# A change to a kernel

A Trainium2 kernel in raw Bass. Each change is traced through the code before it is run; then its result is given, and at the end why.

## The inputs

The reference program's inputs, by name, type and shape:

~~~text
x: float32 [32, 256, 256]
ctx_512: float32 [32, 77, 128]
L0_attn_W_theta: float32 [64, 256]
L0_attn_W_phi: float32 [64, 256]
L0_attn_W_g: float32 [256, 256]
L0_xattn_Wq: float32 [256, 1024]
L0_xattn_Wk: float32 [128, 1024]
L0_xattn_Wv: float32 [128, 1024]
L0_xattn_Wo: float32 [1024, 256]
L0_xattn_bo: float32 [256]
L0_ffn_router_indices: int32 [512, 2]
L0_ffn_routing_weights: float32 [512, 8]
L0_ffn_gate_up_proj: float32 [8, 256, 512]
L0_ffn_gate_up_proj_bias: float32 [8, 512]
L0_ffn_down_proj: float32 [8, 256, 256]
L0_ffn_down_proj_bias: float32 [8, 256]
L1_attn_Wq: float32 [256, 256]
L1_attn_Wk: float32 [256, 256]
L1_attn_Wv: float32 [256, 256]
L1_attn_Wg: float32 [256, 256]
L1_attn_Wgt: float32 [256, 16]
L1_attn_Wo: float32 [256, 256]
L1_xattn_Wq: float32 [256, 256]
L1_xattn_bq: float32 [256]
L1_xattn_Wk: float32 [128, 256]
L1_xattn_bk: float32 [256]
L1_xattn_Wv: float32 [128, 256]
L1_xattn_bv: float32 [256]
L1_ffn_gate_weight: float32 [8, 256]
L1_ffn_ln_gamma: float32 [256]
L1_ffn_ln_beta: float32 [256]
L1_ffn_wi: float32 [8, 256, 1024]
L1_ffn_wo: float32 [8, 1024, 256]
L1_ffn_conf_w1: float32 [128, 256]
L1_ffn_conf_b1: float32 [128]
L1_ffn_conf_w2: float32 [1, 128]
L1_ffn_conf_b2: float32 [1]
L1_ffn_comp_w: float32 [1, 256]
L1_ffn_comp_b: float32 [1]
~~~

## The kernel

This version passes the check below. Parts that the changes do not touch are left out, as marked.

~~~python
from contextlib import ExitStack
import concourse.bass as bass
from concourse import mybir
ALU = mybir.AluOpType
ACT = mybir.ActivationFunctionType
AX = mybir.AxisListType
F32 = mybir.dt.float32
BF16 = mybir.dt.bfloat16
I32 = mybir.dt.int32
P = 128
B, T, D = 32, 256, 256
NT = T // P
KD = D // P
LATENT = 64
def linear_attention(nc, res, ident, x_in, wthT, wphT, wgT, prefetch):
    L2 = 2 * LATENT
    with ExitStack() as ctx:
# ... lines 18 to 21 left out
        def sem(name):
            return ctx.enter_context(nc.semaphore("A_" + name))
# ... lines 24 to 37 left out
        weights, x_loaded, xn_ready, xT_done, xT_ready, tp_done, tp_ready = map(
            sem, "weights x_loaded xn_ready xT_done xT_ready tp_done tp_ready".split())
        tT_done, tT_ready, u_done, u_ready, v_done, v_ready, out_done, out_added = map(
            sem, "tT_done tT_ready u_done u_ready v_done v_ready out_done out_added".split())
# ... lines 42 to 54 left out
        def _(pool):
            def copy_x(b, i):
                if i is not None:
                    pool.wait_ge(u_done, b - 1)
                nc.gpsimd.tensor_copy(xn[:, b % 2 if i is None else i], res[:, b]).then_inc(xn_ready, 1)
# ... lines 60 to 62 left out
            with pool.Fori(1, B // 2) as j:
# ... lines 64 to 67 left out
        def _(pe):
# ... lines 69 to 74 left out
            def project(b):
                pe.wait_ge(xT_ready, b + 1)
# ... lines 77 to 120 left out
            with pe.Fori(1, B // 2 - 1) as j:
# ... lines 122 to 129 left out
        def _(act):
            def copy_x(b):
                act.wait_ge(xT_done, b + 1)
                nc.scalar.activation(xT[:], ps_xT[:], ACT.Copy).then_inc(xT_ready, 1)
# ... lines 134 to 140 left out
            def copy_v(b):
                act.wait_ge(v_done, b + 1)
                nc.scalar.activation(v[:], ps_v[:], ACT.Copy, scale=D ** -0.5).then_inc(v_ready, 1)
            copy_x(0)
            with act.Fori(0, B - 1) as b:
# ... lines 146 to 148 left out
                copy_v(b)
            copy_u(B - 1)
            copy_theta(B - 1)
            copy_v(B - 1)
        @block.vector
        def _(dve):
# ... lines 155 to 164 left out
            with dve.Fori(1, B // 2 - 1) as j:
# ... lines 166 to 182 left out
def cross_attention(nc, res, ident, half, eps, ctxT, ctx_loaded, w, w_loaded):
    H, HD, S = 16, 64, ctxT.shape[2]
# ... lines 185 to 191 left out
    GROUPS = [range(0, 3), range(3, 6), range(6, 8)]
    STEPS = [(k, g) for k in range(KD) for g in range(3)]
    NA = len(STEPS)
    with ExitStack() as ctx:
        def sb(name, shape, dt=F32):
            return ctx.enter_context(nc.sbuf_tensor("B_" + name, shape, dt))
        def psum(name, shape):
            return ctx.enter_context(nc.psum_tensor("B_" + name, shape, F32))
        wqT, wk, wv, wo, bo = (w[k] for k in ("wqT", "wk", "wv", "wo", "bo"))
        st = sb("st", [P, NT, 6])
        mv = sb("mv", [P, NT, 2])
        veps = sb("veps", [P, NT])
        rstd = sb("rstd", [P, NT])
        xn = sb("xn", [P, NT, D])
        xT = sb("xT", [P, 2, KD, T])
        ctx_k = sb("ctx_k", [P, 2, S])
        ctx_v = sb("ctx_v", [P, KB * G])
        kT = sb("kT", [P, MT, 2, S])
        xk = sb("xk", [P, 2, KD, H, S])
        v = sb("v", [P, 2, KB, HQ, HD])
        mx = sb("mx", [P, 2, 2 * HQ])
        prob = sb("prob", [P, 2, 2, HQ, KB * G])
        rsum = sb("rsum", [P, U, 2 * HQ])
        rinv = sb("rinv", [P, U, 2 * HQ])
        pT = sb("pT", [P, KB, HQ, T])
        oT = sb("oT", [P, MT, T])
        ps_s = [psum(f"ps_s{i}", [P, 2, 512]) for i in range(2)]
        ps_m = psum("ps_m", [P, 4, 512])
        def sem(name):
            return ctx.enter_context(nc.semaphore("B_" + name))
        stats, stats_seen, aggr, var_eps, rstd_ready, xn_ready, resid_ready, ctxk_ready, ctxv_ready, pads_ready, seen = map(
            sem, "stats stats_seen aggr var_eps rstd_ready xn_ready resid_ready ctxk_ready ctxv_ready pads_ready seen".split())
        s_done, av_done, xk_done, k_done, v_done, xT_done, w_done = map(
            sem, "s_done av_done xk_done k_done v_done xT_done w_done".split())
        exp_ready, pT_ready, oT_ready, xk_ready, k_ready, v_ready, xT_ready = map(
# ... lines 227 to 232 stand in the diff
            def norm_scale(b):
                pool.wait_ge(aggr, b + 1)
                nc.gpsimd.tensor_tensor(veps[:], mv[:, :, 1], eps[:], ALU.add).then_inc(var_eps, 1)
                pool.wait_ge(var_eps, b + 1)
                nc.gpsimd.tensor_tensor(rstd[:], veps[:], half[:], ALU.pow).then_inc(rstd_ready, 1)
            def keep_residual(b):
                pool.wait_ge(xn_ready, b + 1)
                for t in range(NT):
                    last = nc.gpsimd.tensor_tensor(res[:, b, t], xn[:, t], bo[:], ALU.add)
                last.then_inc(resid_ready, 1)
            def stage_keys(j, b, first=False):
                if not first:
                    pool.wait_ge(k_done, j * 3)
                    pool.sem_inc(seen)
                nc.gpsimd.tensor_copy(ctx_k[:], ctxT[:, b:b + 2] if first else ctxT[:, bass.ds(b, 2)]).then_inc(ctxk_ready, 1)
            def stage_values(b, first=False):
                if not first:
                    pool.wait_ge(v_done, b * 2)
                    pool.sem_inc(seen)
                nc.gpsimd.tensor_copy(ctx_v[:, 0:S], ctxT[:, b]).then_inc(ctxv_ready, 1)
            def batch(b, first=False):
                stage_values(b, first)
                norm_scale(b)
                keep_residual(b)
            nc.gpsimd.memset(ctx_v[:], 0.0).then_inc(pads_ready, 1)
            nc.gpsimd.memset(prob[:], 0.0).then_inc(pads_ready, 1)
            pool.wait_ge(w_loaded, 80)
            pool.wait_ge(ctx_loaded, 16)
            pool.wait_ge(pads_ready, 2)
            stage_keys(0, 0, first=True)
            batch(0, first=True)
            with pool.Fori(0, B // 2 - 1) as j:
# ... lines 265 to 269 left out
        def _(pe):
            def transpose_x(b, bank):
                pe.wait_ge(xn_ready, b + 1)
                for k in range(KD):
                    for t in range(NT):
                        last = nc.tensor.transpose(ps_m[:, bank, k * T + t * P:k * T + (t + 1) * P],
                                                   xn[:, t, k * P:(k + 1) * P], ident[:])
                last.then_inc(xT_done, 1)
            def project_k(g, bank):
                for i, m in enumerate(GROUPS[g]):
                    last = nc.tensor.matmul(ps_m[:, bank, i * 2 * S:(i + 1) * 2 * S], wk[:, m * P:(m + 1) * P],
                                            ctx_k[:].rearrange("p b s -> p (b s)"), start=True, stop=True)
                last.then_inc(k_done, 1)
            def fold_keys(n, banks):
                k, g = STEPS[n]
                for i, m in enumerate(GROUPS[g]):
                    for c in range(2):
                        rows = slice(c * HD, (c + 1) * HD)
                        last = nc.tensor.matmul(ps_m[:, banks[c], i * 2 * S:(i + 1) * 2 * S], wqT[rows, m, k * P:(k + 1) * P],
                                                kT[rows, m].rearrange("p b s -> p (b s)"), start=True, stop=True)
                last.then_inc(xk_done, 1)
            def project_v(kb, bank, col, last):
                for q in range(Q):
                    mm = nc.tensor.matmul(ps_m[q * G:(q + 1) * G, bank, col:col + HQ * HD], ctx_v[:, kb * G:(kb + 1) * G],
# ... lines 294 to 296 left out
            def project_values(b, bank0, bank1, free0, free1):
                pe.wait_ge(ctxv_ready, b + 1)
                free0()
                project_v(0, bank0, 0, False)
                project_v(1, bank0, HQ * HD, True)
                free1()
                project_v(2, bank1, 0, True)
            def scores(u, par):
                for g in range(2):
                    for k in range(KD):
                        for q in range(Q):
                            last = nc.tensor.matmul(
                                ps_s[u % 2][q * G:(q + 1) * G, g, 0:HQ * S], xT[:, par, k, (2 * u + g) * G:(2 * u + g + 1) * G],
                                xk[:, par, k].rearrange("p (r q c) s -> p q r (c s)", r=2, q=Q)[:, q],
                                start=k == 0, stop=k == KD - 1)
                last.then_inc(s_done, 1)
            def values(b, par):
                pe.wait_ge(pT_ready, b * U + U)
                pe.wait_ge(v_ready, b * 2 + 2)
                for r in range(2):
                    for kb in range(KB):
                        for q in range(Q):
                            rows = slice(q * G, (q + 1) * G)
                            for c in range(2):
                                last = nc.tensor.matmul(ps_m[c * HD:(c + 1) * HD, q, r * T:(r + 1) * T], v[rows, par, kb, 2 * r + c],
                                                        pT[rows, kb, 2 * r + c], start=kb == 0, stop=kb == KB - 1)
                last.then_inc(av_done, 1)
            def project_out(b, t, bank):
                pe.wait_ge(oT_ready, b * 2 + 2)
                for m in range(MT):
                    last = nc.tensor.matmul(ps_m[:, bank, 0:D], oT[:, m, t * P:(t + 1) * P], wo[:, m],
                                            start=m == 0, stop=m == MT - 1)
                last.then_inc(w_done, 1)
            def nothing():
                pass
            def even(b, j, prev, more):
# ... lines 333 to 355 stand in the diff
                scores(1, 1)
                pe.wait_ge(v_ready, nb * 2 + 2)
                if more:
                    pe.wait_ge(k_ready, j * 3 + 6)
                values(b, 0)
            def odd(b, j, more):
# ... lines 362 to 380 stand in the diff
                    pe.wait_ge(v_ready, nb * 2 + 2)
                    fold_keys(4, (0, 1))
# ... lines 383 to 389 stand in the diff
                else:
                    pe.wait_ge(res_ready, b * 2)
                values(b, 1)
            pe.wait_ge(w_loaded, 80)
            pe.wait_ge(ctxk_ready, 1)
            for g in range(3):
                project_k(g, g)
            transpose_x(0, 3)
            pe.wait_ge(k_ready, 3)
            pe.wait_ge(xT_ready, 1)
            for n in range(NA):
# ... lines 401 to 408 stand in the diff
            even(0, 0, False, True)
            odd(1, 0, True)
            with pe.Fori(1, B // 2 - 1) as j:
                even(j * 2, j, True, True)
                odd(j * 2 + 1, j, True)
            even(B - 2, B // 2 - 1, True, False)
            odd(B - 1, B // 2 - 1, False)
            project_out(B - 1, 0, 0)
            project_out(B - 1, 1, 1)
        @block.scalar
        def _(act):
            def exponential(b, u):
                p = prob[:, u % 2].rearrange("p g h k -> p (g h) k")[:, :, 0:S]
                act.wait_ge(sub_ready, b * U + u + 1)
                nc.scalar.activation(p, p, ACT.Exp, scale=HD ** -0.5).then_inc(exp_ready, 1)
            def copy_k(j, g, bank):
                ms = GROUPS[g]
                act.wait_ge(k_done, j * 3 + (g + 1))
                nc.scalar.activation(kT[:, ms[0]:ms[-1] + 1].rearrange("p m b s -> p (m b s)"), ps_m[:, bank, 0:len(ms) * 2 * S],
                                     ACT.Copy).then_inc(k_ready, 1)
            def copy_folded(j, n, banks):
# ... lines 430 to 436 stand in the diff
                last.then_inc(xk_ready, 1)
            def copy_x(b, par, bank):
                act.wait_ge(xT_done, b + 1)
                nc.scalar.activation(xT[:, par].rearrange("p k t -> p (k t)"), ps_m[:, bank], ACT.Copy).then_inc(xT_ready, 1)
            def copy_v(b, par, bank0, bank1):
                act.wait_ge(v_done, b * 2 + 1)
                nc.scalar.activation(v[:, par, 0:2].rearrange("p a h d -> p (a h d)"), ps_m[:, bank0], ACT.Copy).then_inc(v_ready, 1)
                act.wait_ge(v_done, b * 2 + 2)
                nc.scalar.activation(v[:, par, 2].rearrange("p h d -> p (h d)"), ps_m[:, bank1, 0:HQ * HD], ACT.Copy)\
                    .then_inc(v_ready, 1)
            def copy_oT(b):
                act.wait_ge(av_done, b + 1)
                for r in range(2):
                    nc.scalar.activation(oT[:, 4 * r:4 * r + 4], ps_m[:, :, r * T:(r + 1) * T], ACT.Copy).then_inc(oT_ready, 1)
            def even(b, j, prev, more):
                nb = b + 1
                if prev:
                    copy_oT(b - 1)
                exponential(b, 1)
                exponential(b, 2)
                exponential(b, 3)
# ... lines 458 to 480 stand in the diff
                    copy_folded(j + 1, 5, (2, 3))
                    exponential(nb, 0)
            for g in range(3):
                copy_k(0, g, g)
            copy_x(0, 0, 3)
            for n in range(NA):
                copy_folded(0, n, (n % 2 * 2, n % 2 * 2 + 1))
            copy_v(0, 0, 0, 1)
            exponential(0, 0)
            even(0, 0, False, True)
            odd(1, 0, True)
            with act.Fori(1, B // 2 - 1) as j:
                even(j * 2, j, True, True)
                odd(j * 2 + 1, j, True)
            even(B - 2, B // 2 - 1, True, False)
            odd(B - 1, B // 2 - 1, False)
            copy_oT(B - 1)
        @block.vector
        def _(dve):
            def norm_stats(b):
                for t in range(NT):
                    last = nc.vector.bn_stats(st[:, t], res[:, b, t])
                last.then_inc(stats, 1)
                dve.wait_ge(stats, b + 1)
                dve.sem_inc(stats_seen)
                for t in range(NT):
                    last = nc.vector.bn_aggr(mv[:, t], st[:, t])
                last.then_inc(aggr, 1)
            def norm_apply(b):
                dve.wait_ge(rstd_ready, b + 1)
                dve.wait_ge(xT_done, b)
                dve.wait_ge(resid_ready, b)
                for t in range(NT):
                    last = nc.vector.tensor_scalar(xn[:, t], res[:, b, t], mv[:, t, 0:1], rstd[:, t:t + 1],
                                                   ALU.subtract, ALU.mult)
                last.then_inc(xn_ready, 1)
            def shift(b, u):
                sc = ps_s[u % 2][:, :, 0:HQ * S].rearrange("p g (h k) -> p g h k", k=S)
                m = mx[:, u % 2].rearrange("p (g h) -> p g h", g=2)
                dve.wait_ge(s_done, b * U + u + 1)
                nc.vector.tensor_reduce(m, sc, AX.X, ALU.max).then_inc(max_ready, 1)
                dve.wait_ge(max_ready, b * U + u + 1)
                nc.vector.tensor_tensor(prob[:, u % 2, :, :, 0:S], sc, m.unsqueeze(3).to_broadcast([P, 2, HQ, S]),
                                        ALU.subtract).then_inc(sub_ready, 1)
            def normalise(b, u, first=False):
                p = prob[:, u % 2].rearrange("p g h k -> p (g h) k")[:, :, 0:S]
                dve.wait_ge(exp_ready, b * U + u + 1)
                nc.vector.tensor_reduce(rsum[:, u], p, AX.X, ALU.add).then_inc(sum_ready, 1)
                dve.wait_ge(sum_ready, b * U + u + 1)
                nc.vector.reciprocal(rinv[:, u], rsum[:, u]).then_inc(inv_ready, 1)
                dve.wait_ge(inv_ready, b * U + u + 1)
                nc.vector.tensor_tensor(p, p, rinv[:, u].unsqueeze(2).to_broadcast([P, 2 * HQ, S]), ALU.mult).then_inc(prob_ready, 1)
                dve.wait_ge(prob_ready, b * U + u + 1)
                if not first:
                    dve.wait_ge(av_done, b)
                for g in range(2):
                    tok = slice((2 * u + g) * G, (2 * u + g + 1) * G)
                    last = nc.vector.transpose(pT[:, :, :, tok].rearrange("p a h j -> p h a j"),
                                               prob[:, u % 2, g].rearrange("p h (a j) -> p h a j", j=G))
                last.then_inc(pT_ready, 1)
# ... lines 541 to 547 stand in the diff
                shift(b, 2)
                if more:
                    norm_stats(nb)
                shift(b, 3)
                if more:
                    norm_apply(nb)
                normalise(b, 2, first)
                if not first:
                    dve.wait_ge(resid_ready, b)
# ... lines 557 to 573 stand in the diff
                add_out(B - 1, t)
def expert_ffn(nc, res, ident, half, idx_d, rw_d, wgu_d, bgu_d, wdn_d, bdn_d, prefetch):
    E, NTOK = wgu_d.shape[0], idx_d.shape[0]
    TI = NTOK // P
    NB = NTOK // T
    with ExitStack() as ctx:
        def sb(name, shape, dt=F32):
            return ctx.enter_context(nc.sbuf_tensor("C_" + name, shape, dt))
        def psum(name, shape):
            return ctx.enter_context(nc.psum_tensor("C_" + name, shape, F32))
        idx = sb("idx", [P, TI, 2], I32)
        idxf = sb("idxf", [P, TI, 2])
        rw = sb("rw", [P, TI, E])
        expert_no = sb("expert_no", [P, E])
        hit = sb("hit", [P, 2, TI, E])
        hits = sb("hits", [P, TI, E])
        coef = sb("coef", [P, TI, E])
        coefT = sb("coefT", [E, TI, P])
        bdn = sb("bdn", [E, D])
        bgu = sb("bgu", [P, E, 2 * KD])
        wgu = sb("wgu", [P, 2, KD, 2 * D])
        wdn = sb("wdn", [P, 2, KD, D])
        st = sb("st", [P, TI, 6])
        mv = sb("mv", [P, TI, 2])
        veps = sb("veps", [P, TI])
        rstd = sb("rstd", [P, TI])
        xn = sb("xn", [P, TI, D])
        xT = sb("xT", [P, KD, NTOK])
        gate = sb("gate", [P, KD, NTOK])
# ... lines 603 to 607 left out
        def sem(name):
            return ctx.enter_context(nc.semaphore("C_" + name))
        in_loaded, gu_loaded0, gu_loaded1, dn_loaded0, dn_loaded1, step, stats, aggr, var_eps, rstd_ready, xn_ready = map(
            sem, "in_loaded gu_loaded0 gu_loaded1 dn_loaded0 dn_loaded1 step stats aggr var_eps rstd_ready xn_ready".split())
        xT_done, xT_ready, coef_ready, cT_done, cT_ready, bias_done, acc_init = map(
            sem, "xT_done xT_ready coef_ready cT_done cT_ready bias_done acc_init".split())
        h_done, h_read, sig_ready, inter_step, inter_ready, d_done, d_read = map(
            sem, "h_done h_read sig_ready inter_step inter_ready d_done d_read".split())
# ... lines 616 to 618 left out
        def _(sp):
# ... lines 620 to 639 left out
            with sp.Fori(0, E // 2 - 2) as j:
# ... lines 641 to 657 left out
        def _(pe):
# ... lines 659 to 671 left out
            pe.wait_ge(xT_ready, 1)
# ... lines 673 to 695 left out
            with pe.Fori(0, E // 2 - 1) as j:
# ... lines 697 to 707 left out
        def _(act):
# ... lines 709 to 711 left out
            last.then_inc(xT_ready, 1)
            act.wait_ge(cT_done, 1)
            nc.scalar.activation(coefT[:], ps_h[2][0:E].rearrange("e (t p) -> e t p", p=P), ACT.Copy).then_inc(cT_ready, 1)
            with act.Fori(0, E) as e:
# ... lines 716 to 718 left out
        def _(dve):
# ... lines 720 to 772 left out
            with dve.Fori(0, E - 1) as e:
# ... lines 774 to 799 left out
def gated_retention(nc, res, ident, half, eps, w, w_loaded, prefetch):
    H, HD, U = RET_H, RET_D, RET_U
    HT = H // 2
    with ExitStack() as ctx:
# ... lines 804 to 807 left out
        wqk, wvg, wgt, wo, upto, after, head_mask, block_mask, sel, nsel = (w[k] for k in (
            "wqk", "wvg", "wgt", "wo",
            "upto",
            "after",
            "head_mask",
            "block_mask",
# ... lines 814 to 868 left out
        def sem(name):
            return ctx.enter_context(nc.semaphore("D_" + name))
        set_ready, stats, seen, aggr, var_eps, rstd_ready, xn_ready, resid_ready = map(
            sem, "set_ready stats seen aggr var_eps rstd_ready xn_ready resid_ready".split())
        xT_done, qk_done, vg_done, z_done, bc_done, bcT_done, qkT_done, qdT_done = map(
            sem, "xT_done qk_done vg_done z_done bc_done bcT_done qkT_done qdT_done".split())
        e_done, s_done, st_done, av_done, o_done, yT_done, w_done = map(
            sem, "e_done s_done st_done av_done o_done yT_done w_done".split())
        xT_ready, qk_raw, vg_raw, ssq_ready, ze_ready, zl_ready, dec_ready, qkT_ready, qdT_ready = map(
            sem, "xT_ready qk_raw vg_raw ssq_ready ze_ready zl_ready dec_ready qkT_ready qdT_ready".split())
        exp_ready, oT_ready, osq_ready, o_ready, eg_ready, yT_ready, norm_step = map(
            sem, "exp_ready oT_ready osq_ready o_ready eg_ready yT_ready norm_step".split())
        z_step, z_ready, ld_ready, f_step, f_ready, qk_ready, v_ready, att_raw, state_ready, oss_ready = map(
            sem, "z_step z_ready ld_ready f_step f_ready qk_ready v_ready att_raw state_ready oss_ready".split())
        y_step, y_ready, sg_step, sg_ready, res_ready = map(sem, "y_step y_ready sg_step sg_ready res_ready".split())
        msq_ready, rms_ready, kqd_ready, att_ready, oms_ready, orms_ready = map(
            sem, "msq_ready rms_ready kqd_ready att_ready oms_ready orms_ready".split())
        block = ctx.enter_context(nc.Block())
        def steps(engine, body):
            body(0, prev=False, nxt=True, nxt2=True)
            with engine.Fori(1, B - 2) as b:
                body(b, prev=True, nxt=True, nxt2=True)
            body(B - 2, prev=True, nxt=True, nxt2=False)
            body(B - 1, prev=True, nxt=False, nxt2=False)
# ... lines 893 to 897 left out
        def _(pool):
# ... lines 899 to 945 left out
            def body(b, prev, nxt, nxt2):
                causal(b, 0)
                if prev:
                    out_scale(b - 1)
                if nxt2:
                    norm_scale(b + 2, True)
                causal(b, 1)
                if nxt2:
                    keep_residual(b + 2)
                causal(b, 2)
                if nxt:
                    qkv_scale(b + 1)
                causal(b, 3)
                if nxt:
                    pool.wait_ge(st_done, b + 1)
                    decayed(b + 1)
# ... lines 962 to 974 left out
        def _(pe):
# ... lines 976 to 982 left out
            def project(b, t, w, bank, done):
                for k in range(KD):
                    last = nc.tensor.matmul(ps_f[bank][:], xT[:, k, t * P:(t + 1) * P], w[:, k], start=k == 0, stop=k == KD - 1)
# ... lines 986 to 1000 left out
            def transpose_qk(b, c, bank):
                pe.wait_ge(qk_ready, b + 1)
                for w in range(2):
                    for hf in range(2):
                        last = nc.tensor.transpose(ps_f[bank][:, (w * 2 + hf) * P:(w * 2 + hf + 1) * P],
# ... lines 1006 to 1012 left out
            def exponents(b, n):
                c, r = n // 2, n % 2
                for bank in range(2):
                    pl = r * HT + bank * 4
                    nc.tensor.matmul(ps_e[:, bank], F[:, c], nsel[:, pl:pl + 4], start=True, stop=False)
                    for i in range(4):
                        last = nc.tensor.matmul(ps_e[:, bank, i * P:(i + 1) * P], sel[:, pl + i], F[:, c], start=False, stop=i == 3)
                last.then_inc(e_done, 1)
            def products(b, n):
                c, r = n // 2, n % 2
                for bank in range(2):
                    rows = slice(32 * (2 * r + bank), 32 * (2 * r + bank) + 32)
                    for hf in range(2):
                        last = nc.tensor.matmul(ps_s[:, bank, hf * T:(hf + 1) * T], kT[rows, c, hf],
                                                q2T[rows, c, hf].rearrange("p e i -> p (e i)"), start=True, stop=True)
                last.then_inc(s_done, 1)
            def values(b, n):
                c, r = n // 2, n % 2
                pe.wait_ge(att_ready, b * U + n + 1)
                for e in range(2):
                    for hf in range(2):
                        for bank in range(2):
                            pair = hf * 4 + 2 * r + bank
                            rows = slice(32 * (2 * hf + bank), 32 * (2 * hf + bank) + 32)
                            last = nc.tensor.matmul(ps_oT[rows, r, c * P:(c + 1) * P],
                                                    v[:, c, pair].rearrange("p a d -> p (a d)")[:, e * HD:e * HD + 32],
                                                    att[:, n % 2, bank * 4 + hf * 2 + e],
# ... lines 1040 to 1052 left out
            def transpose_o(b):
                pe.wait_ge(oT_ready, b + 1)
# ... lines 1055 to 1066 left out
            def project_out(b):
                pe.wait_ge(yT_ready, b + 1)
                for t in range(NT):
                    for k in range(KD):
                        last = nc.tensor.matmul(ps_f[0][:, t * D:(t + 1) * D], yT[:, k, t * P:(t + 1) * P], wo[:, k],
                                                start=k == 0, stop=k == KD - 1)
                last.then_inc(w_done, 1)
            def body(b, prev, nxt, nxt2):
# ... lines 1075 to 1081 left out
                if prev:
# ... lines 1083 to 1086 left out
                if nxt:
                    pe.wait_ge(xT_ready, nb + 1)
# ... lines 1089 to 1094 left out
                if prev:
# ... lines 1096 to 1099 left out
                if prev:
                    pe.wait_ge(oT_ready, b)
# ... lines 1102 to 1114 left out
                if prev:
# ... lines 1116 to 1122 left out
                if prev:
                    project_out(b - 1)
                values(b, 2)
                pe.wait_ge(kqd_ready, b + 1)
                if prev:
                    pe.wait_ge(res_ready, b)
# ... lines 1129 to 1143 left out
            pe.wait_ge(xT_ready, 1)
# ... lines 1145 to 1160 left out
            project_out(B - 1)
        @block.scalar
        def _(act):
# ... lines 1164 to 1166 left out
            def copy_x(b):
                act.wait_ge(xT_done, b + 1)
                nc.scalar.activation(xT[:].rearrange("p k t -> p (k t)"), ps_f[0][:], ACT.Copy).then_inc(xT_ready, 1)
# ... lines 1170 to 1191 left out
            def copy_qkT(b, c, bank):
                act.wait_ge(qkT_done, b * 2 + c + 1)
                ps = ps_f[bank][:].rearrange("p (w f i) -> p w f i", w=2, f=2)
# ... lines 1195 to 1200 left out
            def copy_oT(b):
                act.wait_ge(av_done, b * U + U)
                nc.scalar.activation(oT[:], ps_oT[:], ACT.Copy).then_inc(oT_ready, 1)
# ... lines 1204 to 1213 left out
            def body(b, prev, nxt, nxt2):
                nb = b + 1
                if prev:
                    copy_oT(b - 1)
                exponential(b, 0)
                if nxt:
                    copy_x(nb)
                if prev:
                    out_squares(b - 1)
                    copy_o(b - 1)
                exponential(b, 1)
                act.wait_ge(vg_raw, b * 2 + 2)
                gate_exp(b)
                if nxt:
                    act.wait_ge(kqd_ready, b + 1)
                    copy_qk(nb, 0)
                    squares_qk(nb, 0)
                    copy_qk(nb, 1)
                    softplus(nb)
                act.wait_ge(att_raw, b * U + 1)
                exponential(b, 2)
                if nxt:
                    squares_qk(nb, 1)
                    act.wait_ge(sg_ready, b + 1)
                    copy_vg(nb, 0)
                    squares_v(nb, 0)
                    copy_vg(nb, 1)
                    squares_v(nb, 1)
                    border_decay(nb)
                if prev:
                    copy_y(b - 1)
                act.wait_ge(att_raw, b * U + 2)
                exponential(b, 3)
                if nxt:
                    copy_qkT(nb, 0, 1)
                    copy_qkT(nb, 1, 0)
                    copy_qdT(nb)
# ... lines 1251 to 1269 left out
        def _(dve):
# ... lines 1271 to 1350 left out
            def add_out(b):
                dve.wait_ge(resid_ready, b + 1)
                dve.wait_ge(w_done, b + 1)
                nc.vector.tensor_tensor(res[:, b], res[:, b], ps_f[0][:].rearrange("p (t d) -> p t d", t=NT), ALU.add)\
                    .then_inc(res_ready, 1)
            def body(b, prev, nxt, nxt2):
                nb = b + 1
                attend(b, 0)
                if prev:
                    out_sums(b - 1)
                if nxt2:
                    norm_stats(b + 2)
                silu_inverse(b)
                attend(b, 1)
                if nxt:
                    gate_parts(nb)
                if prev:
                    gated_out(b - 1)
                    dve.wait_ge(y_ready, b)
                silu_gate(b)
                if nxt:
                    log_decay(nb)
                dve.wait_ge(av_done, b * U + 1)
                attend(b, 2)
                if nxt2:
                    norm_apply(b + 2)
                if nxt:
                    scale_qk(nb)
                dve.wait_ge(av_done, b * U + 2)
                attend(b, 3)
                if prev:
                    add_out(b - 1)
                copy_state(b)
                if nxt:
                    dve.wait_ge(e_done, b * U + 4)
                    split_sums(nb)
                    dve.wait_ge(av_done, b * U + 4)
                    scale_v(nb)
# ... lines 1389 to 1402 left out
def single_attention_weights(nc, ctx, S):
    shapes = {"bq": [P, KD], "bk": [P, KD], "wqT": [P, KD, D], "wk": [P, D], "wv": [P, D], "bv": [S, D]}
    w = {k: ctx.enter_context(nc.sbuf_tensor("E_" + k, shape, F32)) for k, shape in shapes.items()}
    return w, ctx.enter_context(nc.semaphore("E_w_loaded"))
def load_single_attention_weights(sp, nc, w, w_loaded, i):
# ... lines 1408 to 1413 left out
    S = w["bv"].shape[0]
    sp.dma_start(w["bv"][:], i["L1_xattn_bv"].rearrange("(a n) -> a n", a=1).partition_broadcast(S)).then_inc(w_loaded, 16)
def cross_attention_and_tokens(nc, res, ident, ctxT, w, w_loaded, logits, gammaT, betaT, gateT, x5_d, out):
    S = ctxT.shape[2]
# ... lines 1418 to 1420 left out
    with ExitStack() as ctx:
# ... lines 1422 to 1425 left out
        def sem(name):
            return ctx.enter_context(nc.semaphore("E_" + name))
# ... lines 1428 to 1443 left out
        ctx_cur = sb("ctx_cur", [P, S])
        kT = sb("kT", [P, KD, S])
        kq = sb("kq", [P, KD, S])
        v = sb("v", [S, D])
        nmx = sb("nmx", [P, NT])
        prob = sb("prob", [P, NT, S])
        rsum = sb("rsum", [P, NT])
        rinv = sb("rinv", [P, NT])
        pT = sb("pT", [S, NT, P])
# ... lines 1453 to 1463 left out
        k_out, kq_out, s_out = (x[:, 0:2 * S].rearrange("p (k s) -> p k s", k=2) for x in (ps_k, ps_kq, ps_s))
        l_out = ps_k[:, 256:256 + NT * E].rearrange("p (t e) -> p t e", t=NT)
        set_ready, bias_ready, stats, seen, aggr, var_eps, rstd_ready, xn_ready, resid_ready, ctx_ready = map(
            sem, "set_ready bias_ready stats seen aggr var_eps rstd_ready xn_ready resid_ready ctx_ready".split())
        xT_done, k_done, kq_done, v_done, s_done, pT_done, o_done, nT_done, l_done = map(
            sem, "xT_done k_done kq_done v_done s_done pT_done o_done nT_done l_done".split())
        xT_ready, k_ready, kq_ready, v_ready, max_ready, exp_ready, pT_ready, inv_ready, res_ready = map(
            sem, "xT_ready k_ready kq_ready v_ready max_ready exp_ready pT_ready inv_ready res_ready".split())
        scale_step, scale_ready, n5_ready, x5_ready, tok_ready, l_ready, x5_out, fin_out = map(
            sem, "scale_step scale_ready n5_ready x5_ready tok_ready l_ready x5_out fin_out".split())
        block = ctx.enter_context(nc.Block())
        def steps(engine, body):
# ... lines 1476 to 1479 left out
            with engine.Fori(3, B - 2) as b:
# ... lines 1481 to 1518 left out
            def body(b, att, nxt, nxt2, sums, x5, tok):
                if nxt2:
                    stage_context(b + 2)
                if nxt2 or sums:
                    norm_scale(b + 2, 0 if nxt2 else 1, 2 if sums else 1)
                if sums:
                    x5_scales(b - 1, b + 2)
                if nxt2:
                    keep_residual(b + 2)
# ... lines 1528 to 1539 left out
        def _(pe):
# ... lines 1541 to 1557 left out
            def project_v(b):
                pe.wait_ge(v_ready, b)
                nc.tensor.matmul(ps_v[0:S, 0:D], ctx_cur[:], wv[:], start=True, stop=True).then_inc(v_done, 1)
            def scores(b):
                pe.wait_ge(xT_ready, b + 1)
# ... lines 1563 to 1569 left out
            def transpose_probs(b):
                pe.wait_ge(exp_ready, b * NT + NT)
                for t in range(NT):
                    last = nc.tensor.transpose(ps_p[0:S, t * P:(t + 1) * P], prob[:, t], ident[:])
                last.then_inc(pT_done, 1)
            def values(b):
                pe.wait_ge(pT_ready, b + 1)
                pe.wait_ge(v_ready, b + 1)
                pe.wait_ge(res_ready, b * NT)
# ... lines 1579 to 1593 left out
            def body(b, att, nxt, nxt2, sums, x5, tok):
                if att:
                    scores(b)
                if tok:
                    pe.wait_ge(l_ready, b - 3)
                if nxt:
                    project_k(b + 1)
                if tok:
                    transpose_n5(b - 3)
                if nxt:
                    transpose_x(b + 1)
                    project_v(b + 1)
                if att:
                    transpose_probs(b)
                if nxt:
                    fold_q(b + 1)
                if tok:
                    route_logits(b - 3)
                if att:
                    values(b)
# ... lines 1614 to 1621 left out
        def _(act):
            def copy_x(b):
                act.wait_ge(xT_done, b + 1)
                nc.scalar.activation(xT[:], ps_x[:], ACT.Copy).then_inc(xT_ready, 1)
# ... lines 1626 to 1638 left out
            def copy_pT(b):
                act.wait_ge(pT_done, b + 1)
                nc.scalar.activation(pT[:].rearrange("s t i -> s (t i)"), ps_p[0:S, 0:NT * P], ACT.Copy).then_inc(pT_ready, 1)
# ... lines 1642 to 1646 left out
            def body(b, att, nxt, nxt2, sums, x5, tok):
                if nxt:
                    copy_k(b + 1)
                if att:
                    exponential(b)
                if tok:
                    tokens(b - 3)
                if att:
                    copy_pT(b)
                if nxt:
                    copy_x(b + 1)
                    copy_kq(b + 1)
# ... lines 1659 to 1664 left out
        def _(dve):
            def norm_stats(first, last_of):
                for i, b in enumerate((first, last_of)):
                    if b is not None:
# ... lines 1669 to 1671 left out
            def norm_aggregate(n, first, last_of):
                dve.wait_ge(stats, n + 1)
                dve.sem_inc(seen)
                for i, b in enumerate((first, last_of)):
                    if b is not None:
# ... lines 1677 to 1690 left out
            def copy_v(b):
                dve.wait_ge(v_done, b + 1)
                nc.vector.tensor_tensor(v[:], ps_v[0:S, 0:D], bv[:], ALU.add).then_inc(v_ready, 1)
# ... lines 1694 to 1696 left out
            def add_out(b):
# ... lines 1698 to 1700 left out
                for t in range(NT):
                    nc.vector.scalar_tensor_tensor(res[:, b, t], ps_o[:, t], rinv[:, t:t + 1], res[:, b, t],
                                                   ALU.mult, ALU.add).then_inc(res_ready, 1)
# ... lines 1704 to 1717 left out
            def body(b, att, nxt, nxt2, sums, x5, tok):
                if att:
                    maxima(b)
                batches = (b + 2 if nxt2 else None, b - 1 if sums else None)
                if sums:
                    dve.wait_ge(res_ready, b * NT)
                if nxt2 or sums:
                    norm_stats(*batches)
                if x5:
                    x5_apply(b - 2)
                    dve.wait_ge(x5_ready, b - 1)
                if nxt2 or sums:
                    norm_aggregate(b + 2, *batches)
                if att:
                    invert_sums(b)
                if tok:
                    copy_logits(b - 3)
                if att:
                    add_out(b)
                if nxt:
                    copy_v(b + 1)
                if nxt2:
                    norm_apply(b + 2)
# ... lines 1741 to 1746 left out
            copy_v(0)
# ... lines 1748 to 1751 left out
def route(nc, ones, logits, before, table, capacity, xg, prefetch):
# ... lines 1753 to 1756 left out
    with ExitStack() as ctx:
        def sb(name, shape, dt=F32):
            return ctx.enter_context(nc.sbuf_tensor("G_" + name, shape, dt))
        def sem(name):
            return ctx.enter_context(nc.semaphore("G_" + name))
# ... lines 1762 to 1767 left out
        first = sb("first", [P, NTILE])
# ... lines 1769 to 1795 left out
        consts, chain, shifted_ready, expo_ready, onehot_ready, parts_ready, content_ready, counted, match_ready, placed = map(
            sem, "consts chain shifted_ready expo_ready onehot_ready parts_ready content_ready counted match_ready placed".split())
# ... lines 1798 to 1814 left out
        def _(pe):
# ... lines 1816 to 1827 left out
            with pe.Fori(1, NTILE // MATCHES - 1) as j:
# ... lines 1829 to 1837 left out
        def _(dve):
# ... lines 1839 to 1887 left out
            with dve.Fori(1, NTILE // MATCHES) as j:
# ... lines 1889 to 1899 left out
def moe_ffn(nc, ident, half, gammaT, betaT, table, x5_d, xg, wi, wo, w_in, wi_d, wo_d, out, capacity):
    E, _, I = wi_d.shape
# ... lines 1902 to 1905 left out
    with ExitStack() as ctx:
# ... lines 1907 to 1910 left out
        def sem(name):
            return ctx.enter_context(nc.semaphore("H_" + name))
# ... lines 1913 to 1925 left out
        gathered0, gathered1, staged, kept, scattered = map(
            sem, "gathered0 gathered1 staged kept scattered".split())
        stats, seen, aggr, var_eps, rstd_ready, ng_ready, xT_done, tok_ready, h_done, h_ready, d_done, sum_ready, fin_ready = map(
            sem, "stats seen aggr var_eps rstd_ready ng_ready xT_done tok_ready h_done h_ready d_done sum_ready fin_ready".split())
# ... lines 1930 to 1932 left out
        def _(sp):
            with sp.Fori(0, E // 2 - 1) as j:
# ... lines 1935 to 1938 left out
        def _(pool):
# ... lines 1940 to 1947 left out
            def gather(e, u, n):
                if n is None:
                    pool.wait_ge(kept, e - 1)
                    pool.sem_inc(seen)
                nc.gpsimd.tensor_copy(slots[:, u], table[:, bass.ds(e * TI, TI)] if n is None else table[:, n * TI:(n + 1) * TI])\
# ... lines 1953 to 1971 left out
            def body(e, u, more, more2):
                if more:
                    norm_scale(e * 2 + 1, EPS)
                norm_scale(e * 2 + 2 if more else E * 2 - 1, EPS / 4)
                keep_slots(e, u)
                if more2:
                    gather(e + 2, u, None)
                scatter(e)
# ... lines 1980 to 1982 left out
            with pool.Fori(0, E // 2 - 1) as j:
# ... lines 1984 to 1989 left out
        def _(pe):
# ... lines 1991 to 2014 left out
            def body(e, u, j, first=False, more=True):
                pe.wait_ge(w_in[u], j * 32 + 32)
                pe.wait_ge(tok_ready, e + 1)
                for m in range(MI):
                    hidden(e, u, m, first)
                down(e, u, first, range(TI // 2))
                if more:
                    transpose(e + 1)
                down(e, u, first, range(TI // 2, TI))
# ... lines 2024 to 2026 left out
            with pe.Fori(1, E // 2 - 1) as j:
# ... lines 2028 to 2030 left out
            body(E - 1, 1, E // 2 - 1, more=False)
        @block.scalar
        def _(act):
# ... lines 2034 to 2038 left out
            def body(e, more):
                for m in range(MI):
                    act.wait_ge(h_done, e * MI + m + 1)
                    nc.scalar.activation(hT[:, m], ps_h[m % 2][:], ACT.Gelu).then_inc(h_ready, 1)
                if more:
                    tokens(e + 1)
            tokens(0)
            with act.Fori(0, E - 1) as e:
# ... lines 2047 to 2049 left out
        def _(dve):
# ... lines 2051 to 2079 left out
            with dve.Fori(1, E // 2) as j:
# ... lines 2081 to 2095 left out
def program(nc, i, out):
    with ExitStack() as ctx:
# ... lines 2098 to 2102 left out
        ctxT = ctx.enter_context(nc.sbuf_tensor("ctxT", [P, B, i["ctxT"].shape[2]], F32))
# ... lines 2104 to 2122 left out
        before = ctx.enter_context(nc.sbuf_tensor("before", [P, P], F32))
# ... lines 2124 to 2149 left out
        I = wi_d.shape[2]
# ... lines 2151 to 2201 left out
~~~

## The check

Each version is built for the chip and then run in the instruction-level simulator with its race detector on. The run must end, and the outputs must be finite and agree with the reference within bounds. A version can fail by a data race, a semaphore race, a deadlock, NaN or inf, wrong values, a read of memory that it has not written, or a refusal by the build. The simulator fills memory that was never written with NaN and refuses most reads of bytes that still belong to an earlier tile.

## Change 1, to the kernel above

~~~diff
--- before.py
+++ after.py
@@ -227,6 +227,7 @@
             sem, "exp_ready pT_ready oT_ready xk_ready k_ready v_ready xT_ready".split())
         max_ready, sub_ready, sum_ready, inv_ready, prob_ready, res_ready = map(
             sem, "max_ready sub_ready sum_ready inv_ready prob_ready res_ready".split())
+        xk_ready2 = sem("xk_ready2")
         block = ctx.enter_context(nc.Block())
         @block.gpsimd
         def _(pool):
@@ -333,23 +334,23 @@
                 nb = b + 1
                 pe.wait_ge(sub_ready, b * U + 1)
                 scores(2, 0)
-                if prev:
-                    project_out(b - 1, 0, 0)
                 pe.wait_ge(sub_ready, b * U + 2)
                 scores(3, 0)
                 if prev:
+                    project_out(b - 1, 0, 0)
                     project_out(b - 1, 1, 1)
                 transpose_x(nb, 2)
                 if more:
                     pe.wait_ge(ctxk_ready, j + 2)
                     project_k(0, 3)
-                project_values(nb, 0, 1, (lambda: pe.wait_ge(res_ready, b * 2 - 1)) if prev else nothing,
-                               (lambda: pe.wait_ge(res_ready, b * 2)) if prev else nothing)
-                pe.wait_ge(xT_ready, nb + 1)
-                if more:
+                    pe.wait_ge(xT_ready, nb + 1)
                     project_k(1, 2)
                     pe.wait_ge(k_ready, j * 3 + 4)
                     project_k(2, 3)
+                else:
+                    pe.wait_ge(xT_ready, nb + 1)
+                project_values(nb, 0, 1, (lambda: pe.wait_ge(res_ready, b * 2 - 1)) if prev else nothing,
+                               (lambda: pe.wait_ge(res_ready, b * 2)) if prev else nothing)
                 pe.wait_ge(sub_ready, b * U + 3)
                 scores(0, 1)
                 pe.wait_ge(sub_ready, b * U + 4)
@@ -362,19 +363,21 @@
                 nb = b + 1
                 pe.wait_ge(sub_ready, b * U + 1)
                 scores(2, 1)
-                project_out(b - 1, 0, 0)
                 pe.wait_ge(sub_ready, b * U + 2)
                 scores(3, 1)
                 if more:
+                    pe.wait_ge(oT_ready, b * 2)
                     fold_keys(0, (2, 3))
-                project_out(b - 1, 1, 1)
+                project_out(b - 1, 0, 0)
                 if more:
                     pe.wait_ge(xk_ready, j * NA + 7)
                     fold_keys(1, (2, 3))
+                project_out(b - 1, 1, 1)
+                if more:
+                    pe.wait_ge(xk_ready, j * NA + 8)
+                    fold_keys(2, (2, 3))
                     pe.wait_ge(res_ready, b * 2 - 1)
                     transpose_x(nb, 0)
-                    pe.wait_ge(xk_ready, j * NA + 8)
-                    fold_keys(2, (2, 3))
                     project_values(nb, 1, 0, lambda: pe.wait_ge(res_ready, b * 2), lambda: pe.wait_ge(xT_ready, nb + 1))
                     pe.wait_ge(xk_ready, j * NA + 9)
                     fold_keys(3, (2, 3))
@@ -383,7 +386,8 @@
                     pe.wait_ge(xk_ready, j * NA + 10)
                     fold_keys(5, (2, 3))
                     pe.wait_ge(sub_ready, b * U + 3)
-                    pe.wait_ge(xk_ready, j * NA + 12)
+                    pe.wait_ge(xk_ready, j * NA + NA)
+                    pe.wait_ge(xk_ready2, j * 2 + 4)
                     scores(0, 0)
                     pe.wait_ge(sub_ready, b * U + 4)
                     scores(1, 0)
@@ -401,8 +405,10 @@
                 if n >= 2:
                     pe.wait_ge(xk_ready, n - 1)
                 fold_keys(n, (n % 2 * 2, n % 2 * 2 + 1))
+            pe.wait_ge(xk_ready2, 1)
             project_values(0, 0, 1, lambda: pe.wait_ge(xk_ready, NA - 1), nothing)
             pe.wait_ge(xk_ready, NA)
+            pe.wait_ge(xk_ready2, 2)
             scores(0, 0)
             scores(1, 0)
             pe.wait_ge(v_ready, 2)
@@ -430,7 +436,7 @@
                 k, g = STEPS[n]
                 ms = GROUPS[g]
                 act.wait_ge(xk_done, j * NA + (n + 1))
-                for c in range(2):
+                for c in range(2 if n < NA - 2 else 1):
                     last = nc.scalar.activation(xk[:, :, k].rearrange("p b (m c) s -> p c m b s", c=2)[:, c, ms[0]:ms[-1] + 1],
                                                 ps_m[:, banks[c], 0:len(ms) * 2 * S].rearrange("p (m b s) -> p m b s", b=2, s=S),
                                                 ACT.Copy)
@@ -458,23 +464,23 @@
                 copy_x(nb, 1, 2)
                 if more:
                     copy_k(j + 1, 0, 3)
-                copy_v(nb, 1, 0, 1)
-                if more:
                     copy_k(j + 1, 1, 2)
                     copy_k(j + 1, 2, 3)
+                copy_v(nb, 1, 0, 1)
                 exponential(nb, 0)
             def odd(b, j, more):
                 nb = b + 1
                 copy_oT(b - 1)
                 exponential(b, 1)
+                if more:
+                    copy_folded(j + 1, 0, (2, 3))
                 exponential(b, 2)
                 if more:
-                    copy_folded(j + 1, 0, (2, 3))
+                    copy_folded(j + 1, 1, (2, 3))
                 exponential(b, 3)
                 if more:
-                    copy_folded(j + 1, 1, (2, 3))
+                    copy_folded(j + 1, 2, (2, 3))
                     copy_x(nb, 0, 0)
-                    copy_folded(j + 1, 2, (2, 3))
                     copy_v(nb, 0, 1, 0)
                     copy_folded(j + 1, 3, (2, 3))
                     copy_folded(j + 1, 4, (0, 1))
@@ -541,7 +547,13 @@
             def add_out(b, t):
                 dve.wait_ge(w_done, b * 2 + t + 1)
                 nc.vector.tensor_tensor(res[:, b, t], res[:, b, t], ps_m[:, t, 0:D], ALU.add).then_inc(res_ready, 1)
-            def body(b, first=False, more=True):
+            def copy_folded(j, n, bank):
+                k, g = STEPS[n]
+                ms = GROUPS[g]
+                dve.wait_ge(xk_done, j * NA + (n + 1))
+                nc.vector.tensor_copy(xk[:, :, k].rearrange("p b (m c) s -> p c m b s", c=2)[:, 1, ms[0]:ms[-1] + 1],
+                                      ps_m[:, bank, 0:len(ms) * 2 * S].rearrange("p (m b s) -> p m b s", b=2, s=S)).then_inc(xk_ready2, 1)
+            def body(b, j=None, first=False, more=True):
                 nb = b + 1
                 normalise(b, 0, first)
                 normalise(b, 1, first)
@@ -557,17 +569,25 @@
                     add_out(b - 1, 0)
                     add_out(b - 1, 1)
                 normalise(b, 3, first)
+                if j is not None:
+                    copy_folded(j + 1, 4, 1)
+                    copy_folded(j + 1, 5, 3)
                 if more:
                     shift(nb, 0)
                     shift(nb, 1)
             dve.wait_ge(pads_ready, 2)
             norm_stats(0)
             norm_apply(0)
+            copy_folded(0, 4, 1)
+            copy_folded(0, 5, 3)
             shift(0, 0)
             shift(0, 1)
             body(0, first=True)
-            with dve.Fori(1, B - 1) as b:
-                body(b)
+            body(1, 0)
+            with dve.Fori(1, B // 2 - 1) as j:
+                body(j * 2)
+                body(j * 2 + 1, j)
+            body(B - 2)
             body(B - 1, more=False)
             dve.wait_ge(resid_ready, B)
             for t in range(NT):
~~~

### Trace

1. The hunks in order.
- A semaphore `xk_ready2` is added.
- PE `even`: both `project_out` calls follow `scores(3, 0)`. `project_k(1, 2)` and `project_k(2, 3)` now come before `project_values`. Touches ps_m banks 0-3, xT_ready, k_ready, res_ready.
- PE `odd`: `fold_keys(0..2)` interleave with `project_out`, and a wait on oT_ready is added.
- PE `odd` tail: `xk_ready, j * NA + 12` becomes `j * NA + NA`, plus `xk_ready2, j * 2 + 4`.
- PE prologue: waits `xk_ready2, 1` and `xk_ready2, 2`.
- ACT `copy_folded`: for n of 4 and 5 it copies only c = 0.
- ACT `even`/`odd`: order follows the PE.
- DVE: a new `copy_folded` for c = 1 of steps 4 and 5. `body` takes j, and the loop runs over pairs.

2. Constants: KD = 256 // 128 = 2, so STEPS has 2 × 3 = 6 entries and NA = 6. Steps 4 and 5 are k = 1 with groups 1 and 2. B = 32, so the pair loop runs j = 1..14.

3. DVE operand: `nc.vector.tensor_copy(xk[...][:, 1, ms[0]:ms[-1] + 1], ps_m[:, bank, ...])`. It is an fp32 PSUM read into SBUF with three free dims, the view the ACT copy used. One PSUM input is legal. ACT takes c = 0 from `banks[0]` and DVE c = 1 from `banks[1]`: bank 0 against 1 for step 4, and 2 against 3 for step 5. The banks differ, so the two copies do not collide. Their xk bytes are interleaved heads and disjoint.

4. Prologue. Is bank 1 free before `project_values(0, 0, 1, ...)`? DVE reads it for step 4 and raises xk_ready2 to 1, which PE awaits. ACT's half is covered by `xk_ready, NA - 1` = 5. Before `scores(0, 0)` PE waits for xk_ready 6 and xk_ready2 2, so all of xk is written. DVE waits for xk_done 5 and 6, which PE reaches without further DVE work. The prologue is ordered.

5. DVE trips. `body(1, 0)`, then b = 2..29 by pairs, then 30, then 31. Copies run for j = 0..14, as PE `odd` with `more` does. After pair j, xk_ready2 stands at 2 + 2(j + 1) = 2j + 4: 4 at j = 0 and 32 at j = 14. The new wait agrees with that count.

6. PE `even`. `transpose_x(nb, 2)` and `project_k(0, 3)` overwrite banks that `copy_oT(b - 1)` reads. `project_out` has waited for `oT_ready` at (b - 1) * 2 + 2 = 2b, both increments. `project_k(1, 2)` follows `xT_ready, nb + 1`, hence `copy_x`. `project_k(2, 3)` follows `k_ready, j * 3 + 4`, hence the first `copy_k`. ACT's order is copy_x, three copy_k, copy_v, matching PE. `values(b, 0)` then waits for v_ready and `k_ready, j * 3 + 6`. In the last even trip bank 3 has no new reader and bank 2 is covered by xT_ready. This hunk holds.

7. Can the new `odd` order deadlock? `fold_keys(0, (2, 3))` waits `oT_ready, b * 2`, from `copy_oT(b - 1)` at the head of ACT's `odd`. ACT then runs exp 1, fold 0, exp 2, fold 1, exp 3, fold 2. PE issues folds 0, 1 and 2 with waits 7, 8 on xk_ready (j = 0), each met by the preceding ACT copy. DVE reaches its copies after `normalise(b, 3)`, which needs exp 3; ACT issues that before fold 2. `add_out(b - 1, ...)` needs w_done, raised by the two `project_out` calls. No cycle appears in these lines. Overwriting xk is also safe from older readers: `fold_keys` comes after `scores(3, 1)`, and the Trainium skill's TensorE page says matmuls complete in program order, so xk_done implies those scores have finished.

8. The changed tail of `odd`: `pe.wait_ge(xk_ready, j * NA + NA)`. What value marks the ACT copies of this pair? The prologue gives 6. Pair j calls `copy_folded(j + 1, n, ...)` with one increment each, so step n brings xk_ready to (j + 1) * 6 + n + 1. At j = 0: step 0 gives 7, step 3 gives 10, step 4 gives 11, step 5 gives 12. That agrees with the surviving waits 7, 8, 9, 10. The changed wait asks for 0 * 6 + 6 = 6, already met since the prologue. The removed one asked for 12. At j = 14 the wait is 90 against a needed 96.

9. Does anything else order ACT's steps 4 and 5 before `scores(0, 0)`? PE last waited for xk_ready 10, which covers steps 0 to 3. `xk_ready2, j * 2 + 4` covers DVE's copies, and DVE's `copy_folded` waits on xk_done from PE, not on any ACT copy. `sub_ready, b * U + 3` and `+ 4` come from `shift(b, 2)` and `shift(b, 3)`, earlier in DVE's body. `v_ready, nb * 2 + 2` comes from `copy_v`, which ACT issues before step 3. None follows ACT's steps 4 and 5.

10. Consequence: `scores(0, 0)` reads `xk[:, par, k]` for k = 1 across all heads, while ACT writes c = 0 of groups 1 and 2 for that same k, with no edge between them. `values(b, 1)` follows with waits only on `pT_ready, b * U + U` and `v_ready, b * 2 + 2`. It writes ps_m banks 0 and 2, which those ACT copies read. That is a second unordered pair, and the Trainium skill's PSUM page names simultaneous accesses to one bank and quadrant a collision.

11. Could the weak wait count as a semaphore race instead? Only ACT increments xk_ready, in its own order, and 6 was reached and observed in the prologue. The wait is well defined but too low. The memory accesses are what lack an order.

12. Ranking: in `odd(1, 0)`, the read of xk by `scores(0, 0)` against ACT's steps 4 and 5 is met first, and its ordering edge is missing on every schedule. The ps_m reuse comes after it. The other hunks hold. The forecast is a data race.

Verdict before the run: it fails with a data race (chance of passing: 3 in 100).

### Result

The version failed with a data race.

~~~text
RaceCondition: Single-core race (core 0)
READ(B_xk) without proper synchronization with prior op WRITE(B_xk) which is Activation instruction #172, but this READ is only synchronized with Activation instructions through #171.
Prior Instruction I-1805 : ACT Activation wait:S[B_xk_done]>=11 out=[dt.float32@B_xk_set+1694:[[4928, 128], [154, 3], [2464, 2], [1, 77]]] in=[dt.float32@B_ps_m_set:[[2048, 128], [1, 462]], 0, 1, 0] func=ActivationFunctionType.Copy  update:S[B_xk_ready]++1
Current Instruction I-922 :  PE Matmult out=[dt.float32@B_ps_s0_set:[[1024, 32], [1, 308]]] in=[dt.float32@B_xk_set+1232:[[4928, 128], [616, 2], [1, 154]], dt.float32@B_xT_set+256:[[1024, 128], [1, 32]]] start_tensor_calc=False stop_tensor_calc=True tile_size=(128, 32) tile_position=(0, 0) 
~~~

## Trying a fix

Step 8 found it: `j * NA + NA` is 6 at j = 0. The ACT write behind `B_xk_done` >= 11 is `copy_folded(1, 4, (0, 1))`, Activation #172; xk_ready 10 covers only through #171. A repair must wait for `j * NA + 12`, before both `scores(0, 0)` and `values(b, 1)`.

~~~diff
--- before.py
+++ after.py
@@ -387,5 +387,5 @@
                     fold_keys(5, (2, 3))
                     pe.wait_ge(sub_ready, b * U + 3)
-                    pe.wait_ge(xk_ready, j * NA + NA)
+                    pe.wait_ge(xk_ready, j * NA + 2 * NA)
                     pe.wait_ge(xk_ready2, j * 2 + 4)
                     scores(0, 0)
~~~

At j = 0 the wait becomes 12, and at j = 14 it becomes 96, the counts after ACT's step 5. ACT reaches those copies before `exponential(nb, 0)`, so the higher wait closes no cycle. `xk_ready2` still covers DVE's half, and banks 0 to 3 are free for `values(b, 1)`. The remaining risk is a fault in the reordered hunks or left-out Pool lines that the first race hid. Chance of passing: 92 in 100.

The patched version passed the check.

The run confirms that a wait of `j * NA + 2 * NA` closes the reported race; the patched version was not run on a chip. The patch cures the fault: the wait is met once ACT's step 5 is done. It gives up no part of the change, since DVE keeps its half under `xk_ready2`. No other printed wait needs mending. The reordered hunks passed together and were not tested alone.

## Why change 1 failed

The deciding rule is in the Trainium skill's overview: engines run in parallel and synchronize only through semaphores. Before the change ACT copied both halves, and the wait for `j * NA + 12` held PE until all six steps of the pair were done. `xk_ready2` covers DVE's c = 1 half alone. With the low wait, a chip could read the previous pair's folded keys; not run there.

The trace in hindsight. Steps 8 and 9 decided it, and both hold. The message settles step 10's first pair. It does not name the second pair, the writes of `values(b, 1)` to ps_m against ACT's last two copies; in the code that pair lacks an order too, but no run reported it. The patched version orders both pairs, since its wait stands before `scores(0, 0)` and `values(b, 1)`.

To carry over. When the count of a wait is rewritten, recount the increments up to the access it guards at the first loop trip, including those made in the prologue. When a copy is split between two engines, do this for each half: a wait on one engine's semaphore covers the other engine's half only if the increment it counts is itself ordered after that half.
